# A change to a kernel

A Trainium2 kernel in raw Bass for eight cores. Each change is traced through the code before it is run; then its result is given, and at the end why.

## The inputs

From the reference program:

~~~python
kernel_name = 'mk_decoder_preln_d2_seqx_r8_5ab0f9'
~~~

The reference program's inputs, by name, type and shape, before any split over the cores:

~~~text
x: float32 [2, 256, 512]
ctx_4096: float32 [2, 512, 512]
L0_attn_Wq: float32 [512, 512]
L0_attn_bq: float32 [512]
L0_attn_Wk: float32 [256, 512]
L0_attn_bk: float32 [256]
L0_attn_Wv: float32 [256, 512]
L0_attn_bv: float32 [256]
L0_xattn_x1_scale: float32 [1]
L0_xattn_x1_zp: float32 [1]
L0_xattn_x2_scale: float32 [1]
L0_xattn_x2_zp: float32 [1]
L0_ffn_W: float32 [512, 512]
L0_ffn_b: float32 [512]
L1_attn_w_qkv: float32 [1536, 512]
L1_attn_b_qkv: float32 [1536]
L1_attn_w_out: float32 [512, 512]
L1_attn_b_out: float32 [512]
L1_xattn_Wq: float32 [512, 4096]
L1_xattn_Wk: float32 [512, 1024]
L1_xattn_Wv: float32 [512, 1024]
L1_xattn_Wo: float32 [4096, 512]
L1_xattn_q_norm_w: float32 [128]
L1_xattn_k_norm_w: float32 [128]
L1_ffn_base_W: float32 [512, 512]
L1_ffn_base_b: float32 [512]
L1_ffn_router_W: float32 [15, 512]
L1_ffn_router_b: float32 [15]
L1_ffn_A: float32 [8, 16, 512]
L1_ffn_B: float32 [8, 512, 16]
L1_ffn_expert_map: int32 [15]
~~~

## The kernel

This version passes the check below. Parts that the changes do not touch are left out, as marked.

~~~python
from contextlib import ExitStack
import numpy as np
import concourse.bass as bass
from concourse import mybir
F32 = mybir.dt.float32
BF16 = mybir.dt.bfloat16
I32 = mybir.dt.int32
ALU = mybir.AluOpType
ACT = mybir.ActivationFunctionType
AX = mybir.AxisListType
CORES = 8
P = 128
D = 512
# ... lines 14 to 16 left out
T = SEQ // P
# ... lines 18 to 21 left out
LN_EPS = 1e-5
ROUND = 12582912.0
NEG = -1.0e30
HD = 16
HG = P // HD
G = D // P
# ... lines 28 to 34 stand in the diff
KT_N = (CTX + SEQ) // P
KEYS = KT_N * P
# ... lines 37 to 51 stand in the diff
    def parts(item):
        return [("part", item, c) for c in range(C)]
    def whole(item):
        return parts(item) + [item]
    def prepare(g, step):
        new, s = g % na == 0, g // na
# ... lines 58 to 66 left out
    if na > 1:
        order += prepare(1, "turn")
    order += extras.get("second", [])
    last = ("project", 1, 1)
    for r in range(3):
        order += [("max", 0, r)] + parts(last)[r:r + 1]
    order += parts(last)[3:] + [last]
# ... lines 74 to 85 stand in the diff
                s, t = (g + 2, 1) if j < 2 else (g + 3, 0)
                item = ("project", s, t) if s < G else item
            fill = parts(item)[2 * (j % 2):2 * (j % 2) + 2] if item else []
            if g + 1 < G and j < 3:
                order.append(("max", g + 1, j))
# ... lines 91 to 101 stand in the diff
                order.append(("turn_att", g - 1))
            if g + 2 < G and j in (split_at, split_at + 1):
                order.extend(prepare(g + 2, "split" if j == split_at else "low"))
# ... lines 105 to 114 stand in the diff
    "first": [("split", 0), ("split", 1)],
    "second": [("split", 2), ("split", 3)],
    (0, 0): [("split", 4)], (0, 1): [("split", 5)], (1, 1): [("quantise_ctx", 0)],
    (1, 3): [("quantise_ctx", 1), ("split", 6)], (2, 0): [("weight_abs",), ("quantise_ctx", 2)],
    (2, 1): [("colsum",), ("weight_sum",), ("split", 7)], (2, 3): [("quantise_w", 0)],
    (3, 1): [("quantise_w", 1)], (3, 3): [("split", 8), ("split", 9)],
# ... lines 121 to 131 left out
STRETCHES = [
# ... lines 133 to 141 left out
def decoder_program(nc, x, m0_scales, ctx_n, ctx_t, a0_w, a0_b, wkv, f0_w, f0_b, a1_w, a1_b, a1_wo, a1_bo,
                    x1_wq, x1_wo, x1_qn, x1_kn, f1_w, f1_b, f1_ar, f1_rb, f1_bt, f1_map, own, out):
    ctx = ExitStack()
    def sb(name, shape, dt=F32):
        return ctx.enter_context(nc.sbuf_tensor(name, shape, dt))
    def sem(name):
        return ctx.enter_context(nc.semaphore(name))
    with ctx:
# ... lines 150 to 155 left out
        ident = sb("ident", [P, P])
# ... lines 157 to 172 left out
        HIGH = sb("HIGH", [P, PIECES * PIECE], BF16)
# ... lines 174 to 176 left out
        late = HIGH[:].bitcast(F32)
# ... lines 178 to 182 left out
        kv = sb("kv", [P, 4 * KVH * KEYS // 2])
        part = KVH * KEYS // 2
        VH, VL = (kv[:, n * part:(n + 1) * part].bitcast(BF16).rearrange("p (k h d) -> p k h d", k=KT_N, h=KVH)
                  for n in (0, 1))
        KTH, KTL = (kv[:, n * part:(n + 1) * part].bitcast(BF16).rearrange("p (h k) -> p h k", h=KVH) for n in (2, 3))
        W0 = kv[:, 0:2 * C * D].rearrange("p (s c m f) -> p s c m f", s=2, c=C, m=4)
# ... lines 189 to 195 stand in the diff
            return room[:, at[0] - n:at[0]]
        W1 = take(G * C * 3 * P).rearrange("p (s c m f) -> p s c m f", s=G, c=C, m=3)
        WO = take(G * D).rearrange("p (g o) -> p g o", g=G)
        brow = take(G * 3 * P)
        nat_at = at[0]
        nat = take(2 * 4 * T * P)
        NAT = nat.rearrange("p (s m n) -> p s m n", s=2, m=4)
        KE = take(2 * T * HG * EXT // 2).bitcast(BF16).rearrange("p (s t e) -> p s t e", s=2, t=T)
# ... lines 204 to 229 stand in the diff
        used = at[0]
        at[0] = 0
        WQ = take(2 * C * D)
        WO1 = take(GQ * D)
        assert at[0] <= G * C * 3 * P
        at[0] = G * C * 3 * P
        wo_more = take(GQ * D)
        PX = take(2 * KEYS).rearrange("p (j k) -> p j k", j=2)
        assert at[0] <= nat_at
        at[0] = nat_at + 2 * 4 * T * P
        wq_more, wo_last = take(C * D), take(GQ * D)
        PXH, PXL = (take(2 * KEYS).bitcast(BF16).rearrange("p (s j k) -> p s j k", s=2, j=2) for _ in range(2))
        PXT = take(6 * 512).bitcast(BF16).rearrange("p (s k a n) -> p s k a n", s=6, k=2, a=2)
        QN = take(2 * 2 * P).rearrange("p (s n) -> p s n", s=2)
# ... lines 244 to 257 stand in the diff
        albb = sb("albb", [P, 3, T * HG], BF16)
        qs = sb("qs", [P, 4])
        qsr = sb("qsr", [P, 2])
        qc = sb("qc", [P, 4])
        qa = sb("qa", [P, T])
# ... lines 263 to 305 left out
        TB = [ctx.enter_context(nc.psum_tensor(f"turn{i}", [P, 512], F32)) for i in range(2)]
        TBb = [b[:].bitcast(BF16) for b in TB]
        Sb = [s.bitcast(BF16) for s in S]
        acc = ctx.enter_context(nc.psum_tensor("acc", [P, 1024], F32))
        OB = [acc[:, 0:512], acc[:, 512:1024]]
# ... lines 311 to 320 left out
        qs_ready, ctx_q, colsum, w_abs, w_sum, w_q = (sem(n) for n in (
# ... lines 322 to 330 left out
        cv_proj, cv_high, cv_low = (sem(f"ctx_v_{n}") for n in ("proj", "high", "low"))
# ... lines 332 to 343 left out
        (g_turned, g_xt, g_lg, g_lgd, g_exp, g_sel, g_selturned, g_selT, g_w, g_wexp, g_h, g_hT, g_y, g_oexp,
         g_out) = (sem(f"f1_{n}") for n in ("turned", "xt", "logits", "logits_max", "exps", "sel", "sel_turned",
                                            "selT", "w", "wexp", "h", "hT", "y", "oexp", "out"))
        class Steps:
# ... lines 348 to 352 left out
            def mark(self, ins):
                self.n += 1
                ins.then_inc(self.s, 1)
# ... lines 356 to 360 left out
            def __call__(self, n):
                return self.sem, self.base + n
        class SelfAttention:
            def __init__(self, n, na, extras, before=None):
                self.na, self.order = na, self_order(na, extras)
# ... lines 366 to 393 stand in the diff
            def high_at(self, item):
                return len(self.highs) - self.highs[::-1].index(item)
            def low_at(self, item):
                return len(self.lows) - self.lows[::-1].index(item)
            def turned_at(self, item):
                return self.turns.index(item) + 1
            def copied_at(self, item):
                on_act = item[0] == "turn_q"
                same = [i for i in self.turns if (i[0] == "turn_q") == on_act]
                return (self.out_act if on_act else self.out_dve)(same.index(item) + 1)
# ... lines 404 to 409 stand in the diff
                    return cv_low, VALUES.index(item[1]) + 1
                if item[0] == "key":
                    return kv_nat, PROJ.index(("proj_k", item[1])) + 1
# ... lines 413 to 422 stand in the diff
        a1 = SelfAttention("a1", 1, A1_EXTRAS, a0)
        PROJ = [i for i in KVSEQ if i[0].startswith("proj")]
        at_inside = len([i for items in STRETCHES[:4] for i in items if i in PROJ])
        PROJ[at_inside:at_inside] = [("proj_k", n) for n in KEYS_INSIDE]
        PROJ_V = [i for i in PROJ if i[0] == "proj_v"]
        def heads(a):
            return a.rearrange("p (n d) -> p n d", d=HD)
        def rows_of(a, first, step=1):
            return a.rearrange("p t (h e d) -> p (t h) e d", h=HG, d=HD)[:, :, first // HD:first // HD + step + 1:step, :]
        def self_pe(pe, s):
            na = s.na
            def ring_free(item):
                n = s.ring.index(item)
                if n >= 2:
                    pe.wait_ge(*s.emptied(s.ring[n - 2]))
                elif s is a1:
                    pe.wait_ge(*kv_emptied(kv_last(n, 4)))
                return n % 2
            def fill_free(f):
                if f >= 2:
# ... lines 443 to 445 left out
                    else:
                        pe.wait_ge(*s.exps(4 * g + r + 1))
            for item in s.order:
                kind = item[0]
                if kind == "part":
                    _, filled, c = item
                    b = ring_free(filled) if c == 0 else s.bank(filled)
                    if filled[0] == "project":
                        _, st, t = filled
                        nw = na + 2
                        if s is a0:
                            pe.wait_ge(s.w_in[st], 16)
# ... lines 458 to 462 left out
                        else:
                            pe.wait_ge(w1_low, st + 1)
# ... lines 465 to 473 left out
                    if c == C - 1:
                        mm.then_inc({"project": s.proj.sem, "value": cv_proj, "key": kv_proj}[filled[0]], 1)
                elif kind in ("turn_k", "turn_q", "turn_m"):
                    b = ring_free(item)
                    n = item[1]
                    if kind == "turn_k":
                        pe.wait_ge(*s.low(s.low_at(("low_k", n))))
                    elif kind == "turn_q":
                        pe.wait_ge(*s.low(s.low_at(("low_q", n))))
                    else:
                        pe.wait_ge(*s.msplit(n + 1))
# ... lines 485 to 491 left out
                elif kind == "max":
                    _, g, r = item
                    f = s.fills.index(item)
                    st = g // na
                    if r == 0:
                        pe.wait_ge(*s.copied_at(("turn_k", st)))
                        pe.wait_ge(*s.copied_at(("turn_q", g)))
                    fill_free(f)
                    qt, w = (0, P) if r == 0 else (1, 2 * P)
# ... lines 501 to 515 left out
                elif kind == "exp":
                    _, g, r = item
                    f = s.fills.index(item)
                    st = g // na
                    if r == 0:
                        pe.wait_ge(*s.copied_at(("turn_m", g)))
# ... lines 522 to 524 left out
                    for bank in banks:
                        nc.tensor.matmul(bank.rearrange("p (n k) -> p n k", n=4)[:, 0:3:2, :], identb[:],
                                         maskk[:].unsqueeze(1).to_broadcast([P, 2, P]), start=True, stop=False)
                    for n, (kt, qt) in enumerate(((0, 0), (0, 1), (1, 1))):
                        for hh, bank in enumerate(banks):
                            rows = slice(hh * EXT, (hh + 1) * EXT)
                            mm = nc.tensor.matmul(bank[:, n * P:(n + 1) * P], KR[rows, st % 2, o + kt * P:o + (kt + 1) * P],
# ... lines 532 to 560 stand in the diff
                elif kind == "out":
                    _, g, t = item
                    if g == 0:
                        fill_free(len(s.fills))
                        pe.wait_ge(bout_in, 32)
                    pe.wait_ge(*s.att(g + 1))
# ... lines 567 to 570 left out
                elif kind == "colsum":
# ... lines 572 to 575 left out
                    mm.then_inc(colsum, 1)
                elif kind == "weight_sum":
                    b = ring_free(item)
                    pe.wait_ge(w_abs, 1)
                    nc.tensor.matmul(TB[b][:, 0:1], ones[:], wab[:], start=True, stop=True).then_inc(w_sum, 1)
        def split_high(act, n):
            act.wait_ge(piece_in[n % STAGES], 16 * (n // STAGES + 1))
            nc.scalar.copy(HIGH[:, n * PIECE:(n + 1) * PIECE], STG[:, n % STAGES, :]).then_inc(piece_high, 1)
        def split_low(pool, n):
            pool.wait_ge(piece_high, n + 1)
            nc.gpsimd.tensor_tensor(LOW[:, n * PIECE:(n + 1) * PIECE], STG[:, n % STAGES, :],
                                    HIGH[:, n * PIECE:(n + 1) * PIECE], ALU.subtract).then_inc(piece_low, 1)
        def load_table(function):
# ... lines 589 to 597 stand in the diff
            pool.wait_ge(w1_high, n + 1)
            nc.gpsimd.tensor_tensor(W1P[n][:, 1], W1[:, n].rearrange("p c m f -> p (c m f)"), W1P[n][:, 0], ALU.subtract
# ... lines 600 to 610 stand in the diff
                    st = item[1]
                    act.wait_ge(*s.nat(T * st + T))
                    if st >= 2:
                        act.wait_ge(*s.turned(s.turned_at(("turn_k", st - 2))))
                    nc.scalar.copy(rows_of(KE[:, st % 2], 0, 2),
# ... lines 616 to 623 stand in the diff
                    if g >= 2:
                        act.wait_ge(*s.turned(s.turned_at(("turn_m", g - 2))))
                    nc.scalar.activation(rows_of(QE[:, g % 2], 0), heads(NAT[:, st % 2, s.queries_of(g)]).unsqueeze(2)
                                         .to_broadcast([P, T * HG, 2, HD]), ACT.Copy, scale=scale).then_inc(s.high.sem, 1)
                elif kind == "turn_q":
                    n = item[1]
                    act.wait_ge(*s.turned(s.turned_at(item)))
                    nc.scalar.copy(QR[:, n % 2, :], TBb[s.bank(item)]).then_inc(s.out_act.sem, 1)
                elif kind == "exp":
                    _, g, r = item
# ... lines 634 to 646 stand in the diff
                    nc.scalar.copy(ATT[:, g, :], TB[s.bank(item)][:, 0:T * P]).then_inc(s.att.sem, 1)
                elif kind == "split":
                    split_high(act, item[1])
                elif kind == "split_w":
                    weights_high(act, item[1])
                elif kind == "table":
                    load_table(ACT.Exp)
                elif kind == "value":
                    n = item[1]
                    act.wait_ge(cv_proj, VALUES.index(n) + 1)
                    act.wait_ge(*a0.proj(G // a0.na * T))
                    value_high(TB[s.bank(item)][:], *CTX_V[n]).then_inc(cv_high, 1)
                elif kind == "key":
                    act.wait_ge(*s.low(s.low_at(("low_q", G - 1))))
                    key_copy(act, ("proj_k", item[1]), TB[s.bank(item)][:])
                elif kind == "key_norm":
# ... lines 663 to 676 stand in the diff
                elif item[0] == "split_w":
                    weights_low(pool, item[1])
                elif item == ("quantise_ctx", 0):
                    pool.wait_ge(ctx_in, 16)
                    pool.wait_ge(qs_ready, 1)
                    nc.gpsimd.tensor_scalar(CXN, CXN, qsr[:, 1:2], qs[:, 3:4], ALU.mult, ALU.add).then_inc(ctx_q, 1)
                elif item == ("quantise_w", 0):
                    pool.wait_ge(small_evac, s.smalls.index(("weight_sum",)) + 1)
# ... lines 685 to 697 stand in the diff
                    _, st, t = item
                    if st == 0 and t == 0:
                        dve.wait_ge(*s.b_in(16))
                    if t == 0 and st >= 2:
                        dve.wait_ge(*s.high(s.high_at(("queries", na * (st - 2) + na - 1))))
                        dve.wait_ge(*s.low(s.low_at(("low_q", na * (st - 2) + na - 1))))
                    dve.wait_ge(*s.proj(T * st + t + 1))
                    row = brow[:, st * nw * P:(st + 1) * nw * P]
                    nc.vector.tensor_tensor(NAT[:, st % 2, 0:nw, t * P:(t + 1) * P],
                                            TB[s.bank(item)][:, 0:nw * P].rearrange("p (m f) -> p m f", m=nw),
                                            row.rearrange("p (m f) -> p m f", m=nw), ALU.add).then_inc(s.nat.sem, 1)
                elif kind == "low_k":
                    st = item[1]
                    if s is a1:
                        ke = KE[:, st % 2].rearrange("p t (h e) -> p (t h) e", h=HG)[:, :, ALI:ALI + 3]
                        steps.mark(nc.vector.tensor_scalar(ke, albb[:].rearrange("p a n -> p n a"), float(0.25 ** st),
                                                           None, ALU.mult))
                    dve.wait_ge(*s.high(s.high_at(("keys", st))))
                    if s is a1:
# ... lines 717 to 724 stand in the diff
                    qe = QE[:, g % 2]
                    steps(nc.vector.memset(qe.rearrange("p t (h e) -> p (t h) e", h=HG)[:, :, MAX:MAX + 2], 0.0))
                    nc.vector.scalar_tensor_tensor(out=rows_of(qe, QLO)[:, :, 0],
                                                   in0=heads(NAT[:, (g // na) % 2, s.queries_of(g)]), scalar=scale,
                                                   in1=rows_of(qe, 0)[:, :, 0], op0=ALU.mult, op1=ALU.subtract
                                                   ).then_inc(s.low.sem, 1)
                elif kind in ("turn_k", "turn_m"):
                    n = item[1]
                    dst = KR if kind == "turn_k" else QR
                    dve.wait_ge(*s.turned(s.turned_at(item)))
                    nc.vector.tensor_copy(dst[:, n % 2, :].bitcast(F32), TB[s.bank(item)][:]).then_inc(s.out_dve.sem, 1)
                elif kind == "max":
                    _, g, r = item
                    f = s.fills.index(item)
                    n, w = (HG, P) if r == 0 else (HG // 2, 2 * P)
                    dst = nmax[:, g % 2, 0, :] if r == 0 else nmax[:, g % 2, 1, (r - 1) * n:r * n]
                    dst = dst.rearrange("p (x e) -> p e x", e=2)
                    dve.wait_ge(*s.scores(f + 1))
                    nc.vector.tensor_reduce(dst, pair[f % 2][:].rearrange("p (e x k) -> p e x k", e=2, k=w), AX.X, ALU.max,
                                            negate=True).then_inc(s.max.sem, 1)
                    if r == 2:
                        rows = QE[:, g % 2].rearrange("p t (h e) -> p t h e", h=HG)
                        dve.wait_ge(*s.max(3 * g + 3))
                        dve.wait_ge(*s.turned(s.turned_at(("turn_q", g))))
# ... lines 749 to 774 stand in the diff
                elif item == ("quantise_ctx", 1):
                    dve.wait_ge(ctx_q, 1)
                    nc.vector.tensor_scalar(CXN, CXN, 0.0, ROUND, ALU.max, ALU.add).then_inc(ctx_q, 1)
                elif item == ("quantise_ctx", 2):
                    dve.wait_ge(ctx_q, 2)
                    nc.vector.tensor_scalar(CXQ[:].rearrange("p k d -> p (k d)"), CXN, ROUND + 255.0, ROUND + 128.0,
                                            ALU.min, ALU.subtract).then_inc(ctx_q, 1)
# ... lines 782 to 784 left out
                elif kind == "weight_abs":
                    dve.wait_ge(fw_in, 16)
                    nc.vector.tensor_reduce(wab[:], FW, AX.X, ALU.add, apply_absolute_value=True).then_inc(w_abs, 1)
                elif kind == "weight_sum":
# ... lines 789 to 791 left out
                    nc.vector.reciprocal(wsc[:, 1:2], wsc[:, 0:1]).then_inc(small_evac, 1)
                    dve.wait_ge(small_evac, s.smalls.index(item) + 1)
                elif kind == "colsum":
                    dve.wait_ge(colsum, 1)
                    nc.vector.tensor_scalar(colb[:], TB[s.bank(item)][:], qc[:, 0:1], qc[:, 1:2], ALU.mult, ALU.add
                                            ).then_inc(small_evac, 1)
                elif kind == "value":
                    n = item[1]
                    dve.wait_ge(cv_high, VALUES.index(n) + 1)
                    value_low(TB[s.bank(item)][:], *CTX_V[n]).then_inc(cv_low, 1)
# ... lines 802 to 822 left out
        KUNITS, VUNITS = CTX_K + LAT_K, CTX_V + LAT_K
        def kv_bank(item):
            return RB[KVSEQ.index(item) % 4]
        def kv_emptied(item):
            kind, n = item
            if kind == "proj_k":
                return kv_nat, PROJ.index(item) + 1
            if kind == "proj_v":
                return kv_vlow, PROJ_V.index(item) + 1
            return kv_ktl, n + 1
        def kv_pe(pe, items):
            for item in items:
                kind, n = item
                at_ = KVSEQ.index(item)
                if at_ >= 4:
                    pe.wait_ge(*kv_emptied(KVSEQ[at_ - 4]))
# ... lines 839 to 847 left out
        def key_copy(act, item, bank=None):
            n = item[1]
            act.wait_ge(kv_proj, PROJ.index(item) + 1)
            if n >= KNS:
                act.wait_ge(kv_turned, n - KNS + 1)
            nc.scalar.copy(KN[:, n % KNS, :], bank if bank is not None else kv_bank(item)).then_inc(kv_nat, 1)
        def key_squares(act, n):
            act.wait_ge(kv_nat, PROJ.index(("proj_k", n)) + 1)
# ... lines 856 to 860 left out
        def kv_act(act, items):
            for item in items:
                kind, n = item
                if kind == "turn_k":
                    kt, half = KUNITS[n]
# ... lines 866 to 869 left out
                else:
# ... lines 871 to 873 left out
                    else:
                        act.wait_ge(kv_proj, PROJ.index(item) + 1)
                        value_high(kv_bank(item), *VUNITS[n]).then_inc(kv_nat, 1)
        def kv_dve(dve, items):
            for item in items:
                kind, n = item
                if kind == "turn_k":
                    kt, half = KUNITS[n]
# ... lines 882 to 886 left out
                elif kind == "proj_v":
                    dve.wait_ge(kv_nat, PROJ.index(item) + 1)
                    value_low(kv_bank(item), *VUNITS[n]).then_inc(kv_vlow, 1)
        def kv_pool(pool, items):
            for kind, n in items:
                if kind == "proj_k":
                    pool.wait_ge(kv_ss, 4 * n + 4)
                    nc.gpsimd.tensor_scalar(ssk[:, n, :], ssk[:, n, :], XD * 1e-6, None, ALU.add).then_inc(kv_eps, 1)
# ... lines 895 to 900 left out
        def ln_stats(dve, n, ready=None, meanwhile=()):
# ... lines 902 to 909 left out
            nc.vector.tensor_scalar(lnve[:], lnmv[:, :, 1], LN_EPS, None, ALU.add).then_inc(ln_var, 1)
# ... lines 911 to 915 left out
        def ln_normalise():
            for t in range(T):
                nc.vector.tensor_scalar(XN[:, t, :], X[:, t, :], lnmv[:, t, 0:1], lnrs[:, t:t + 1], ALU.subtract,
                                        ALU.mult).then_inc(ln_norm, 1)
# ... lines 920 to 929 left out
        def turned_parts_high(act, n):
            for t in range(T):
                act.wait_ge(ln_turned, T * TURNS[n] + t + 1)
                nc.scalar.copy(XTH[:, :, t * P:(t + 1) * P], turned(t)).then_inc(xt_high, 1)
# ... lines 934 to 947 left out
        def kv_last(bank, stretches=len(STRETCHES)):
            return [i for items in STRETCHES[:stretches] for i in items if KVSEQ.index(i) % 4 == bank][-1]
# ... lines 950 to 961 left out
        def _(sp):
# ... lines 963 to 969 left out
            sp.dma_start(W0[:, 0, 0:C // 2], a0_w[0, :, 0:C // 2]).then_inc(a0.w_in[0], 16)
            sp.dma_start(W0[:, 0, C // 2:], a0_w[0, :, C // 2:]).then_inc(a0.w_rest, 16)
            sp.dma_start(brow[:, 0:2 * D], a0_b.partition_broadcast(P)).then_inc(a0.b_in.sem, 16)
            sp.dma_start(qs[:], m0_scales.partition_broadcast(P)).then_inc(scales_in, 16)
            sp.dma_start(W0[:, 1], a0_w[1]).then_inc(a0.w_in[1], 16)
# ... lines 975 to 985 left out
            sp.dma_start(W1[:, 0], a1_w[0]).then_inc(a1.w_in[0], 16)
            piece(6)
            sp.dma_start(W1[:, 1], a1_w[1]).then_inc(a1.w_in[1], 16)
            piece(7)
            sp.dma_start(OWN[:], own).then_inc(own_in, 16)
            for s in range(2, G):
                sp.dma_start(W1[:, s], a1_w[s]).then_inc(a1.w_in[s], 16)
# ... lines 993 to 996 left out
            sp.wait_ge(*a0.nat(G // a0.na * T))
            sp.dma_start(brow[:], a1_b.partition_broadcast(P)).then_inc(a1.b_in.sem, 16)
            sp.dma_start(rbb[:], f1_rb.partition_broadcast(ROWS)).then_inc(f1_small_in, 16)
            sp.dma_start(mapi[:], f1_map).then_inc(f1_small_in, 16)
            sp.wait_ge(*a1.proj(G * T))
# ... lines 1002 to 1004 left out
            sp.wait_ge(*a1.y(T))
# ... lines 1006 to 1009 left out
            for dst, src in ((F1T, f1_w), (AR, f1_ar), (BT, f1_bt), *((f1bb[half], f1_b[cols].partition_broadcast(ROWS))
                                                                     for half, cols in HALVES)):
                sp.dma_start(dst, src).then_inc(late_in, 16)
# ... lines 1013 to 1020 left out
            for half, cols in HALVES:
                sp.dma_start(out[:, cols], OUT[half]).then_inc(out_done, 16)
            sp.wait_ge(out_done, 32)
        @block.gpsimd
        def _(pool):
            nc.gpsimd.memset(onesb[:], 1.0).then_inc(warm, 1)
            nc.gpsimd.memset(ident[:], 0.0).then_inc(zeroed, 1)
# ... lines 1028 to 1035 left out
            nc.gpsimd.tensor_copy(identb[:], ident[:]).then_inc(identb_done, 1)
# ... lines 1037 to 1053 left out
            pool.wait_ge(*a0.proj(G // a0.na * T))
# ... lines 1055 to 1062 left out
            nc.gpsimd.tensor_tensor(X[:], X[:], XN[:], ALU.add).then_inc(rows_set, 1)
# ... lines 1064 to 1082 left out
        def warm_up(n, bank=OB[0]):
# ... lines 1084 to 1087 left out
        def _(pe):
# ... lines 1089 to 1097 left out
            for item in a0.ring[-2:]:
                pe.wait_ge(*a0.emptied(item))
            kv_pe(pe, STRETCHES[0])
            pe.wait_ge(*a0.done(G))
# ... lines 1102 to 1139 left out
            for item in a1.ring[-2:]:
                pe.wait_ge(*a1.emptied(item))
# ... lines 1142 to 1150 left out
            def ring_free(item):
                n = XRING.index(item)
                if n >= 2:
                    pe.wait_ge(*x_emptied(XRING[n - 2]))
                else:
                    pe.wait_ge(*kv_emptied(kv_last(x_bank(item))))
                return x_bank(item)
# ... lines 1158 to 1169 left out
            def turn_q(h):
# ... lines 1171 to 1201 left out
            def probs_v(h, i):
                if i == 0 and h > 0:
                    pe.wait_ge(x_ot, h)
                if h == 0 and i == 0:
                    pe.wait_ge(cv_low, len(VALUES))
                    pe.wait_ge(kv_vlow, PROJ_V.index(("proj_v", 9)) + 1)
                    pe.wait_ge(*kv_emptied(kv_last(2)))
# ... lines 1209 to 1217 left out
            def project_out(h):
                if h == 0:
                    pe.wait_ge(*kv_emptied(kv_last(3)))
# ... lines 1221 to 1269 left out
            for i, (_, cols) in enumerate(HALVES):
                pe.wait_ge(y_evac, i + 1)
                nc.tensor.matmul(own_sum(i), fold[:], YS[:, cols], start=False, stop=True).then_inc(y_fold, 1)
# ... lines 1273 to 1300 left out
            nc.tensor.transpose(TB[0][0:ROUTES, 0:ROWS], selp[:, 0:ROUTES], ident[0:ROWS, 0:ROWS]).then_inc(g_selturned, 1)
# ... lines 1302 to 1304 left out
            nc.tensor.matmul(TB[1][:, 0:ROWS], oexp, selT, start=True, stop=True).then_inc(g_w, 1)
# ... lines 1306 to 1309 left out
        def _(act):
            for t in range(T):
                act.wait_ge(ln_turned, t + 1)
                nc.scalar.copy(XT[:, :, t * P:(t + 1) * P], turned(t)).then_inc(xt_act, 1)
# ... lines 1314 to 1321 left out
            nc.scalar.copy(XQT[:, 0:2, :].rearrange("p c n -> p (c n)"), Sb[2][:, 0:512]).then_inc(m0_xqt_a, 1)
# ... lines 1323 to 1332 left out
            nc.scalar.copy(XQT[:, 0:2, :].rearrange("p c n -> p (c n)"), Sb[2][:, 0:512]).then_inc(f0_xqt_a, 1)
# ... lines 1334 to 1347 left out
            nc.scalar.copy(XTS[:].rearrange("p c n -> p (c n)"), S[3][:, 0:C * ROWS]).then_inc(xts_ready, 1)
            def natural(h):
# ... lines 1350 to 1353 left out
                nc.scalar.copy(QN[:, h % 2, :], q_bank(h)[:, 0:2 * XD]).then_inc(q_nat, 1)
            def turned_high(h):
# ... lines 1356 to 1358 left out
                nc.scalar.copy(QTH[:, h % 2, :], qt_bank(h)[:, 0:2 * P]).then_inc(q_high, 1)
            def exps(h, j):
                act.wait_ge(x_nb, 2 * h + j + 1)
                if h > 0:
                    act.wait_ge(x_lo, 2 * (h - 1) + j + 1)
                nc.scalar.activation(PX[:, j, :], pair[j][:, 0:KEYS], ACT.Exp, bias=xnb[:, h, j:j + 1],
                                     scale=cq[:, h, j:j + 1], accum_out=xsum[:, h, j:j + 1]).then_inc(x_exp, 1)
# ... lines 1366 to 1377 left out
            def heads_out(h):
# ... lines 1379 to 1381 left out
                nc.scalar.copy(OT[:, h % 2, :], OB[0][:, 0:2 * P]).then_inc(x_ot, 1)
# ... lines 1383 to 1416 left out
            for _, cols in HALVES:
                nc.scalar.copy(YS[:, cols], OB[1][:, cols]).then_inc(y_evac, 1)
            act.wait_ge(g_turned, 1)
            nc.scalar.copy(XT1[:].rearrange("p c n -> p (c n)"), S[1][:, 0:C * ROWS]).then_inc(g_xt, 1)
# ... lines 1421 to 1424 left out
            nc.scalar.copy(selT, TB[0][0:ROUTES, 0:ROWS]).then_inc(g_selT, 1)
            act.wait_ge(g_w, 1)
            nc.scalar.mul(wexp, TB[1][:, 0:ROWS], 2.0).then_inc(g_wexp, 1)
        @block.vector
        def _(dve):
# ... lines 1430 to 1459 left out
            dve.wait_ge(*a0.done(G))
# ... lines 1461 to 1463 left out
            nc.vector.tensor_scalar(qb[:], qb[:], -1.0, qs[:, 1:2], ALU.mult, ALU.add).then_inc(m0_affine, 1)
# ... lines 1465 to 1477 left out
            nc.vector.tensor_copy(xqt[:, 256:512], S[3][:, 0:256]).then_inc(m0_xqt_d, 1)
# ... lines 1479 to 1481 left out
            for t in range(T):
                dve.wait_ge(m0_prod, t + 1)
                nc.vector.scalar_tensor_tensor(out=TMP[:, t, :], in0=S[t], scalar=rowc[:, t:t + 1], in1=colb[:],
                                               op0=ALU.add, op1=ALU.add).then_inc(m0_y, 1)
                dve.wait_ge(m0_y, 2 * t + 1)
                nc.vector.scalar_tensor_tensor(out=X[:, t, :], in0=TMP[:, t, :], scalar=qc[:, 2:3], in1=X[:, t, :],
                                               op0=ALU.mult, op1=ALU.add).then_inc(m0_y, 1)
# ... lines 1489 to 1563 left out
            def probs_low(h, j):
                dve.wait_ge(x_hi, 2 * h + j + 1)
                dve.wait_ge(x_ri, 2 * h + j + 1)
                nc.vector.scalar_tensor_tensor(out=PXL[:, h % 2, j, :], in0=PX[:, j, :], scalar=xri[:, h, j:j + 1],
                                               in1=PXH[:, h % 2, j, :], op0=ALU.mult, op1=ALU.subtract).then_inc(x_lo, 1)
# ... lines 1569 to 1636 left out
def laid_out(inputs):
# ... lines 1638 to 1644 left out
    half = [slice(i * P, (i + 1) * P) for i in range(4)]
# ... lines 1646 to 1693 left out
~~~

## The check

Each version is built for the chip and then run in the instruction-level simulator with its race detector on. The run must end, and the outputs must be finite and agree with the reference within bounds. A version can fail by a data race, a semaphore race, a deadlock, NaN or inf, wrong values, a read of memory that it has not written, or a refusal by the build. The simulator fills memory that was never written with NaN and refuses most reads of bytes that still belong to an earlier tile.

## Change 1, to the kernel above

~~~diff
--- before.py
+++ after.py
@@ -28,7 +28,7 @@
 SCALE0 = float(1.0 / np.sqrt(np.float32(32)))
 SCALE1 = 0.25
 RING = 4
-LAG = 3
+LAG = 2
 XD = 128
 KVH = 8
 GQ = 4
@@ -37,15 +37,14 @@
 NE = 8
 RANK = 16
 ROUTES = 2 * NE - 1
+ROOM = 24320
 PIECE = 1024
 PIECES = 10
 STAGES = 4
 KNS = 3
 EXT = 64
 KHI, KLO, QLO, ALI, MAX = 0, HD, 2 * HD, 3 * HD, 3 * HD + 3
-VW = 2 * HD + 1
-SOON = 2 * (HG // 2)
-LOW_ON_DVE = tuple(range(4 * G - 5, 4 * G, 2))
+VW = 32
 def self_order(na, extras):
     order = []
     split_at = 0 if na > 1 else 2
@@ -74,12 +73,9 @@
     if na == 1:
         order += prepare(1, "split") + prepare(1, "low") + whole(("project", 2, 0))
     order += [("turn_m", 0)] + (prepare(1, "turn") if na == 1 else []) + extras.get("start", [])
-    late = []
     for g in range(G):
         if g > 0:
             order.append(("turn_m", g))
-        order += late
-        late = []
         for j in range(HG // 2):
             item = extras.get(("fill", g, j // 2))
             if na == 1:
@@ -91,11 +87,14 @@
             order.append(("exp", g, j))
             order.extend(fill[:1])
             if item and j % 2:
-                late = [item] if item[0] == "value" and (g, j) == (G - 2, HG // 2 - 1) else []
-                order.extend(fill[1:] + ([] if late else [item]))
+                order.extend(fill[1:] + [item])
             q = 4 * g + j - LAG
-            if q >= 0:
-                order.append(("pv", q // 4, q % 4))
+            if q >= 0 and q % 2:
+                order.append(("pv", q // 4, q % 4 // 2))
+            if q >= 0 and q % 4 == 3:
+                order.append(("gather", q // 4))
+            if q >= 4 and q % 4 == 0:
+                order.append(("turn_o", q // 4 - 1))
             if item and j % 2 == 0:
                 order.extend(fill[1:])
             if j == 3 and na == 1 and 0 < g < G - 1:
@@ -105,10 +104,12 @@
             order.extend(extras.get((g, j), []))
         if g + 2 < G:
             order.extend(prepare(g + 2, "turn"))
-    ends = [("pv", q // 4, q % 4) for q in range(4 * G - LAG, 4 * G)]
+    ends = [("pv", G - 1, 1), ("gather", G - 1)]
     if na == 1:
-        ends = (ends[:1] + [("out", 0, t) for t in range(T)] + [("turn_att", G - 2)] + ends[1:] + [("out", 1, t) for t in range(T)] +
-                [("out", 2, 0), ("turn_att", G - 1), ("out", 2, 1)] + [("out", G - 1, t) for t in range(T)])
+        ends = ([("out", 0, t) for t in range(T)] + [("turn_att", G - 2)] + ends + [("out", 1, t) for t in range(T)] +
+                [("turn_o", G - 1), ("out", 2, 0), ("out", 2, 1), ("turn_att", G - 1)] + [("out", G - 1, t) for t in range(T)])
+    else:
+        ends = ends + [("turn_o", G - 1)]
     order.extend(ends)
     return order
 A0_EXTRAS = {
@@ -189,7 +190,7 @@
         CXN = kv[:, 4096:4096 + CT * D]
         STG = kv[:, 6144:6144 + STAGES * PIECE].rearrange("p (s n) -> p s n", s=STAGES)
         FW = kv[:, 10240:10240 + C * D]
-        room = sb("room", [P, 24128])
+        room = sb("room", [P, ROOM])
         at = [0]
         def take(n):
             at[0] += n
@@ -204,26 +205,23 @@
         QE = take(2 * T * HG * EXT // 2).bitcast(BF16).rearrange("p (s t e) -> p s t e", s=2, t=T)
         KR = take(2 * 512).bitcast(BF16).rearrange("p (s n) -> p s n", s=2)
         QR = take(2 * 512).bitcast(BF16).rearrange("p (s n) -> p s n", s=2)
-        VX = take(3 * T * HG * (VW + 1) // 2).bitcast(BF16).rearrange("p (s a e) -> p s a e", s=3, e=VW + 1)
+        VX = take(3 * T * HG * VW).rearrange("p (s a e) -> p s a e", s=3, e=VW)
         WID = 3 * P
         pe32 = take(RING * 2 * WID)
         PE32 = pe32.rearrange("p (r h k) -> p r h k", r=RING, h=2)
-        peh = take(RING * WID)
-        PEH = peh.bitcast(BF16).rearrange("p (r h k) -> p r h k", r=RING, h=2)
-        pel = take(RING * WID)
-        PEL = pel.bitcast(BF16).rearrange("p (r h k) -> p r h k", r=RING, h=2)
+        quant = take(T * D)
+        OTS = quant[:, 0:HG // 4 * T * P]
         SET = C * 3 * P
-        assert SET == RING * WID
         W1P = [w.bitcast(BF16).rearrange("p (a n) -> p a n", a=2)
-               for w in (pel, *(room[:, n * SET:(n + 1) * SET] for n in range(G - 1)))]
+               for w in (take(SET), *(room[:, n * SET:(n + 1) * SET] for n in range(G - 1)))]
         att = take(G * T * P)
         ATT = att.rearrange("p (g n) -> p g n", g=G)
         CXQ = att.bitcast(BF16).rearrange("p (k d) -> p k d", k=CT)
         AT = take(T * P).rearrange("p (t f) -> p t f", t=T)
         TMP = pe32[:, 0:T * D].rearrange("p (t d) -> p t d", t=T)
         GEL = pe32[:, T * D:2 * T * D].rearrange("p (t d) -> p t d", t=T)
-        XQ = peh[:, 0:T * D // 2].bitcast(BF16).rearrange("p (t d) -> p t d", t=T)
-        xqt = peh[:, T * D // 2:T * D]
+        XQ = quant[:, 0:T * D // 2].bitcast(BF16).rearrange("p (t d) -> p t d", t=T)
+        xqt = quant[:, T * D // 2:T * D]
         XQT = xqt.bitcast(BF16).rearrange("p (c n) -> p c n", c=C)
         KN = nat[:, 0:KNS * D].rearrange("p (s d) -> p s d", s=KNS)
         SQJ = nat[:, KNS * D:KNS * D + 4 * P].rearrange("p (s d) -> p s d", s=4)
@@ -244,14 +242,13 @@
         QTH, QTL = (take(2 * P).bitcast(BF16).rearrange("p (s n) -> p s n", s=2) for _ in range(2))
         OT = take(2 * 2 * P).rearrange("p (s n) -> p s n", s=2)
         XTS = take(C * ROWS).rearrange("p (c n) -> p c n", c=C)
-        assert max(at[0], used) <= 24128, (at[0], used)
+        assert max(at[0], used) <= ROOM, (at[0], used)
         WQs = [WQ[:, 0:C * D], WQ[:, C * D:2 * C * D], wq_more]
         WOs = [WO1, wo_more, wo_last]
         WQs = [w.rearrange("p (c f) -> p c f", c=C) for w in WQs]
         WOs = [w.rearrange("p (h f) -> p h f", h=GQ) for w in WOs]
         nmax = sb("nmax", [P, 2, 2, HG])
         rinv = sb("rinv", [P, T * HG])
-        olow = sb("olow", [P, T * HG, HD])
         osc = sb("osc", [P, T, P])
         posk = sb("posk", [P, T])
         albf = sb("albf", [P, 1, T * HG])
@@ -366,28 +363,27 @@
                 self.w_in = [sem(f"{n}_w_in{i}") for i in range(G // na)]
                 self.w_rest = sem(f"{n}_w_rest") if na > 1 else None
                 sets = G // na
-                ends = {"b_in": 16, "proj": T * sets, "nat": T * sets, "high": 2 * sets + G, "low": 2 * sets + G,
+                ends = {"b_in": 16, "proj": T * sets, "nat": T * sets, "high": 2 * sets + G, "low": sets + G,
                         "turned": sets + 2 * G, "out_act": G, "out_dve": sets + G, "scores": 7 * G, "max": 3 * G,
-                        "msplit": G, "exps": 4 * G, "phigh": 4 * G, "plow": 4 * G - len(LOW_ON_DVE), "plow_dve": len(LOW_ON_DVE), "pv": 4 * G, "o": G, "done": G,
+                        "msplit": G, "exps": 4 * G, "pv": 2 * G, "gathered": G, "o_turned": G, "o": G, "done": G,
                         "att_turned": 0, "att": 0, "y": 0}
                 self.counts = {}
                 for w, end in ends.items():
                     old = before.counts[w] if before else None
                     self.counts[w] = Count(old.sem if old else sem(f"attention_{w}"), old.end if old else 0, end)
                 (self.proj, self.nat, self.high, self.low, self.turned, self.out_act, self.out_dve, self.scores,
-                 self.max, self.msplit, self.exps, self.phigh, self.plow, self.plow_dve, self.pv, self.o, self.done, self.att_turned,
+                 self.max, self.msplit, self.exps, self.pv, self.gathered, self.o_turned, self.o, self.done, self.att_turned,
                  self.att, self.y, self.b_in) = (self.counts[w] for w in (
                      "proj", "nat", "high", "low", "turned", "out_act", "out_dve", "scores", "max", "msplit",
-                     "exps", "phigh", "plow", "plow_dve", "pv", "o", "done", "att_turned", "att", "y", "b_in"))
-                kinds = ("turn_k", "turn_q", "turn_m", "turn_att", "colsum", "weight_sum")
+                     "exps", "pv", "gathered", "o_turned", "o", "done", "att_turned", "att", "y", "b_in"))
+                kinds = ("turn_k", "turn_q", "turn_m", "turn_o", "turn_att", "colsum", "weight_sum")
                 self.ring = [i[1] if i[0] == "part" else i for i in self.order
                              if i[0] in kinds or (i[0] == "part" and i[2] == 0)]
                 self.fills = [i for i in self.order if i[0] in ("max", "exp")]
                 self.turns = [i for i in self.order if i[0] in ("turn_k", "turn_q", "turn_m")]
                 self.highs = [i for i in self.order for _ in range(2 if i[0] == "keys" else 1)
                               if i[0] in ("keys", "queries")]
-                self.lows = [i for i in self.order for _ in range(2 if i[0] == "low_k" else 1)
-                             if i[0] in ("low_k", "low_q")]
+                self.lows = [i for i in self.order if i[0] in ("low_k", "low_q")]
                 self.smalls = [i for i in self.order if i[0] in ("colsum", "weight_sum")]
             def bank(self, item):
                 return self.ring.index(item) % 2
@@ -404,6 +400,8 @@
             def emptied(self, item):
                 if item[0] == "project":
                     return self.nat(T * item[1] + item[2] + 1)
+                if item[0] == "turn_o":
+                    return self.o(item[1] + 1)
                 if item[0] == "turn_att":
                     return self.att(item[1] + 1)
                 if item[0] == "value":
@@ -413,10 +411,6 @@
                 if item in self.smalls:
                     return small_evac, self.smalls.index(item) + 1
                 return self.copied_at(item)
-            def low_done(self, q):
-                if q in LOW_ON_DVE:
-                    return self.plow_dve(LOW_ON_DVE.index(q) + 1)
-                return self.plow(q + 1 - sum(i < q for i in LOW_ON_DVE))
             def queries_of(self, g):
                 return 2 + g % self.na
         a0 = SelfAttention("a0", 2, A0_EXTRAS)
@@ -532,29 +526,38 @@
                                                   QR[rows, g % 2, o + qt * P:o + (qt + 1) * P], start=False, stop=(n == 2))
                     mm.then_inc(s.scores.sem, 1)
                 elif kind == "pv":
-                    _, g, r = item
-                    q = 4 * g + r
-                    if r == 0 and g > 0:
-                        pe.wait_ge(*s.o(g))
-                    if s is a1 and q == 0:
-                        for bank in (2, 3):
-                            pe.wait_ge(*kv_emptied(kv_last(bank, 4)))
-                    pe.wait_ge(*s.low_done(q))
-                    for hh in range(2):
-                        h = 2 * r + hh
-                        for qt in range(T):
-                            for kt in range(qt + 1):
-                                o = (qt + kt) * P
-                                v = VX[:, (g // na) % 3, kt * HG + h, 0:VW]
-                                dst = OB[qt][:, h * VW:(h + 1) * VW]
-                                nc.tensor.matmul(dst, PEH[:, q % RING, hh, o:o + P], v, start=(kt == 0), stop=False)
-                                mm = nc.tensor.matmul(dst, PEL[:, q % RING, hh, o:o + P], v, start=False,
-                                                      stop=(kt == qt))
+                    _, g, half = item
+                    st = g // na
+                    if half == 0:
+                        pe.wait_ge(*s.high(s.high_at(("keys", st))))
+                        if g >= 2:
+                            pe.wait_ge(*s.gathered(g - 1))
+                    if s is a1 and half == 0 and g < 2:
+                        pe.wait_ge(*kv_emptied(kv_last(2 + g, 4)))
+                    pe.wait_ge(*s.exps(4 * g + 2 * half + 2))
+                    cols = half * T * P
+                    for kt in range(T):
+                        for j in range(4):
+                            r, hh = 2 * half + j // 2, j % 2
+                            o = kt * 2 * P
+                            mm = nc.tensor.matmul(OB[g % 2][j * VW:(j + 1) * VW, cols + kt * P:cols + T * P],
+                                                  VX[:, st % 3, kt * HG + 4 * half + j, :],
+                                                  PE32[:, (4 * g + r) % RING, hh, o:o + (T - kt) * P],
+                                                  start=(kt == 0), stop=(kt == T - 1))
                     mm.then_inc(s.pv.sem, 1)
+                elif kind == "turn_o":
+                    g = item[1]
+                    b = ring_free(item)
+                    pe.wait_ge(*s.gathered(g + 1))
+                    for t in range(T):
+                        for half in range(2):
+                            mm = nc.tensor.transpose(TB[b][:, (2 * t + half) * P:(2 * t + half + 1) * P],
+                                                     OTS[:, (half * T + t) * P:(half * T + t + 1) * P], ident[:])
+                    mm.then_inc(s.o_turned.sem, 1)
                 elif kind == "turn_att":
                     g = item[1]
                     b = ring_free(item)
-                    pe.wait_ge(*s.done(g + 1))
+                    pe.wait_ge(*s.o(g + 1))
                     for t in range(T):
                         mm = nc.tensor.transpose(TB[b][:, t * P:(t + 1) * P], AT[:, t, :], ident[:])
                     mm.then_inc(s.att_turned.sem, 1)
@@ -589,9 +592,7 @@
             nc.scalar.activation(tabled[:], neghalf[:, 0:1], function).then_inc(table_in, 1)
         def weights_high(act, n):
             act.wait_ge(a1.w_in[n], 16)
-            if n == 0:
-                act.wait_ge(*a0.pv(4 * G))
-            else:
+            if n > 0:
                 act.wait_ge(w1_low, n)
             nc.scalar.copy(W1P[n][:, 0], W1[:, n].rearrange("p c m f -> p (c m f)")).then_inc(w1_high, 1)
         def weights_low(pool, n):
@@ -600,11 +601,6 @@
                                     ).then_inc(w1_low, 1)
         def self_act(act, s, scale):
             na = s.na
-            def high(q):
-                act.wait_ge(*s.exps(q + 1))
-                if q >= RING:
-                    act.wait_ge(*s.pv(q - RING + 1))
-                nc.scalar.copy(PEH[:, q % RING], PE32[:, q % RING]).then_inc(s.phigh.sem, 1)
             for item in s.order:
                 kind = item[0]
                 if kind == "keys":
@@ -616,8 +612,8 @@
                                    heads(NAT[:, st % 2, 0]).unsqueeze(2).to_broadcast([P, T * HG, 2, HD])
                                    ).then_inc(s.high.sem, 1)
                     if st >= 3:
-                        act.wait_ge(*s.pv(4 * na * (st - 2)))
-                    nc.scalar.copy(VX[:, st % 3, :, HD:2 * HD], heads(NAT[:, st % 2, 1])).then_inc(s.high.sem, 1)
+                        act.wait_ge(*s.pv(2 * na * (st - 2)))
+                    nc.scalar.copy(VX[:, st % 3, :, 0:HD], heads(NAT[:, st % 2, 1])).then_inc(s.high.sem, 1)
                 elif kind == "queries":
                     g = item[1]
                     st = g // na
@@ -634,13 +630,15 @@
                     q, f = 4 * g + r, s.fills.index(item)
                     act.wait_ge(*s.scores(f + 1))
                     if q >= RING:
-                        act.wait_ge(*s.low_done(q - RING))
+                        act.wait_ge(*s.pv((q - RING) // 2 + 1))
                     nc.scalar.activation(PE32[:, q % RING], pair[f % 2][:].rearrange("p (h k) -> p h k", h=2)[:, :, 0:WID],
                                          ACT.Exp).then_inc(s.exps.sem, 1)
-                    if 1 <= q <= SOON:
-                        high(q - 1)
-                    if q >= SOON:
-                        high(q)
+                elif kind == "gather":
+                    g = item[1]
+                    act.wait_ge(*s.pv(2 * g + 2))
+                    if g > 0:
+                        act.wait_ge(*s.o_turned(g))
+                    nc.scalar.copy(OTS[:], OB[g % 2]).then_inc(s.gathered.sem, 1)
                 elif kind == "turn_att":
                     g = item[1]
                     act.wait_ge(*s.att_turned(g + 1))
@@ -663,14 +661,7 @@
                     key_squares(act, item[1])
         def self_pool(pool, s):
             for item in s.order:
-                if item[0] == "exp" and 4 * item[1] + item[2] not in LOW_ON_DVE:
-                    q = 4 * item[1] + item[2]
-                    if q >= RING:
-                        pool.wait_ge(*s.pv(q - RING + 1))
-                    pool.wait_ge(*s.phigh(q + 1))
-                    nc.gpsimd.tensor_tensor(PEL[:, q % RING], PE32[:, q % RING], PEH[:, q % RING],
-                                            ALU.subtract).then_inc(s.plow.sem, 1)
-                elif item[0] == "key_norm":
+                if item[0] == "key_norm":
                     kv_pool(pool, [("proj_k", item[1])])
                 elif item[0] == "split":
                     split_low(pool, item[1])
@@ -685,13 +676,6 @@
                     nc.gpsimd.tensor_scalar(FW, FW, wsc[:, 1:2], ROUND, ALU.mult, ALU.add).then_inc(w_q, 1)
         def self_dve(dve, s, scale, steps):
             na, nw = s.na, s.na + 2
-            accv = acc[:].rearrange("p (t n) -> p t n", t=T)[:, :, 0:HG * VW].rearrange("p t (h e) -> p t h e", h=HG)
-            olow4 = olow[:].rearrange("p (t h) d -> p t h d", t=T)
-            def probs_low(q):
-                dve.wait_ge(*s.pv(q - RING + 1))
-                dve.wait_ge(*s.phigh(q + 1))
-                nc.vector.tensor_tensor(PEL[:, q % RING], PE32[:, q % RING], PEH[:, q % RING],
-                                        ALU.subtract).then_inc(s.plow_dve.sem, 1)
             for item in s.order:
                 kind = item[0]
                 if kind == "project":
@@ -717,8 +701,6 @@
                         steps.wait()
                     nc.vector.tensor_tensor(rows_of(KE[:, st % 2], KLO)[:, :, 0], heads(NAT[:, st % 2, 0]),
                                             rows_of(KE[:, st % 2], KHI)[:, :, 0], ALU.subtract).then_inc(s.low.sem, 1)
-                    nc.vector.tensor_tensor(VX[:, st % 3, :, 0:HD], heads(NAT[:, st % 2, 1]),
-                                            VX[:, st % 3, :, HD:2 * HD], ALU.subtract).then_inc(s.low.sem, 1)
                 elif kind == "low_q":
                     g = item[1]
                     dve.wait_ge(*s.high(s.high_at(("queries", g))))
@@ -749,26 +731,19 @@
                         steps(nc.vector.tensor_copy(rows[:, :, :, MAX], nmax[:, g % 2]))
                         nc.vector.tensor_tensor(rows[:, :, :, MAX + 1], nmax[:, g % 2], rows[:, :, :, MAX],
                                                 ALU.subtract).then_inc(s.msplit.sem, 1)
-                elif kind == "pv" and 4 * item[1] + item[2] + 2 in LOW_ON_DVE and item[2] < 3:
-                    probs_low(4 * item[1] + item[2] + 2)
-                elif kind == "pv" and item[2] == 3:
+                elif kind == "turn_o":
                     g = item[1]
-                    dve.wait_ge(*s.pv(4 * g + 4))
-                    steps.mark(nc.vector.reciprocal(rinv[:].rearrange("p (t h) -> p t h", t=T), accv[:, :, :, 2 * HD]))
-                    steps(nc.vector.tensor_copy(olow4, accv[:, :, :, 0:HD]))
-                    nc.vector.tensor_tensor(olow4, accv[:, :, :, HD:2 * HD], olow4, ALU.add).then_inc(s.o.sem, 1)
-                    if 4 * g + 5 in LOW_ON_DVE:
-                        probs_low(4 * g + 5)
-                    dve.wait_ge(*s.o(g + 1))
+                    o_turned = TB[s.bank(item)][:].rearrange("p (n e) -> p n e", e=VW)
+                    dve.wait_ge(*s.o_turned(g + 1))
+                    steps(nc.vector.reciprocal(rinv[:], o_turned[:, :, HD]))
                     if s is a1 and g > 0:
                         dve.wait_ge(*s.att_turned(g))
                     dst = AT if s is a1 else osc[:]
-                    div = nc.vector.tensor_tensor(dst.rearrange("p t (h d) -> p (t h) d", h=HG), olow[:],
-                                                  rinv[:].unsqueeze(2).to_broadcast([P, T * HG, HD]), ALU.mult)
-                    if s is a1:
-                        div.then_inc(s.done.sem, 1)
-                    else:
-                        steps(div)
+                    nc.vector.tensor_tensor(dst.rearrange("p t (h d) -> p (t h) d", h=HG), o_turned[:, :, 0:HD],
+                                            rinv[:].unsqueeze(2).to_broadcast([P, T * HG, HD]), ALU.mult
+                                            ).then_inc(s.o.sem, 1)
+                    if s is a0:
+                        dve.wait_ge(*s.o(g + 1))
                         f0 = (g % na) * 2 * P + (g // na) * P
                         nc.vector.tensor_tensor(X[:, :, f0:f0 + P], X[:, :, f0:f0 + P], osc[:], ALU.add
                                                 ).then_inc(s.done.sem, 1)
~~~

### Trace

1. The hunks in order:
   - LAG goes 3→2, VW goes 33→32, ROOM=24320, SOON and LOW_ON_DVE go.
   - `self_order`: the `late` deferral goes; `pv` becomes two halves per group; `gather` and `turn_o` items appear; the ends are reordered.
   - Room: VX becomes fp32 [P,3,16,32]; peh and pel go; `quant`, `OTS` and a private W1P[0] appear; XQ/xqt move to `quant`; `olow` goes.
   - Counts: phigh, plow, plow_dve go; gathered and o_turned come; low is one per `low_k`; pv is 2G.
   - PE: `pv` writes OB[g % 2] in 32-partition strips; `turn_o` is new; `turn_att` waits on `o`.
   - ACT: `weights_high(0)` loses its pv wait; VX goes to columns 0:HD; the exp ring wait changes; `gather` is new.
   - Pool and DVE: the low parts go; the division moves to `turn_o`.

2. Space, with T=2, C=G=4, RING=4. W1 6144, WO 2048, brow 1536 give nat_at 9728. NAT 2048 → 11776. KE, QE, KR, QR at 1024 each → 15872. VX 3·16·32=1536 → 17408. pe32 3072 → 20480. quant 1024 → 21504. W1P[0] 1536 → 23040. att 1024 → 24064. AT 256 → 24320, exactly ROOM. The room grows 768 bytes and `olow` frees 1024, so the total shrinks. The second layout has the same sizes as before, and fitted 24128.

3. Order by hand. Exp index 3 gives q=1: pv(0,0). Index 5 gives q=3: pv(0,1), gather 0. Index 6 gives q=4: turn_o 0. Index 7: pv(1,0). Index 13 (g=3, j=1): pv(2,1), gather 2. Index 14: turn_o 2. Index 15: pv(3,0). The ends hold pv(3,1), gather 3 and turn_o 3. Every half, gather and turn appears exactly once, matching pv 2G and o G.

4. PE32 ring. Can exp overwrite a slot still being read? `act.wait_ge(*s.pv((q - RING) // 2 + 1))`: q=4 waits pv 1, the half holding probabilities 0 and 1; q=6 waits pv 2; q=15 waits pv 6, which is pv(2,1) holding 11. That half precedes PE's exp item 14. The half waits `exps(4g+2half+2)`; pv(3,1) waits 16. No cycle forms, and the slot is protected.

5. The product. Exp stores blocks (0,0),(0,1),(1,1). For kt=0, `o`=0 with 256 columns goes to cols..cols+256; for kt=1, `o`=256 with 128 columns goes to cols+128. Head = 2r+hh = 4half+j, the row chosen from VX. Operands are both fp32, stationary 128×32, output partitions 32j, N≤256, within one bank.

6. Do the four `start=True` matmuls clear one another? The Trainium skill's PSUM page states that clearing is per bank × 32-partition quadrant. Strip j owns quadrant j. All kt=0 matmuls come first, then kt=1 accumulates on set bits in its own quadrant. Half 1's start clears half 0's bits only, after its sums are complete; data stays. Column tiles may share a bank. Values are right.

7. OB reuse. pv(2,0) waits gathered(1), which is gather 0, on the same bank; pv(3,0) waits gathered(2). In a1, g=0 and g=1 wait `kv_last(2 + g, 4)`, the users of banks 2 and 3. After a0, the kv products may write OB: turn_o 3 made PE wait gathered(4) first. The half-1 read race is excluded because gather waits pv(2g+2).

8. OTS. Gather g>0 waits o_turned(g), the transposes of g-1, and turn_o waits gathered(g+1). OTS shares words with XQ: a0's last read comes before `o` and `done`, and the m0 quantised rows come after; a1's gather follows the f0 results through X, norm, projection and scores. Shapes: 512 columns copied from a 512-column bank.

9. Turned layout. Block (2t+half) of TB receives slice (half·T+t), so column = (t·8+4half+j)·32+e. `rearrange("p (n e)")` gives n = t·HG+h, matching `dst`. Column HD is the sum. One PSUM input per DVE op, with rinv in SBUF.

10. TB ring. `emptied(turn_o)` is `o`, incremented by the final reader of the bank; the reciprocal is waited through `steps`. At j=2 a fill's part 0 precedes turn_o, whose bank is the other one. turn_o's predecessor by two is already emptied, and the next ring item comes after the fill's item. For a0 at g=2: weight_sum, fill, turn_o 1, then turn_m 3, which waits the value; without `late`, the value is emptied in order beforehand. At the end turn_o 3 waits for turn_m 3, the ring item before turn_o 2, and `a0.ring[-2:]` covers both turns.

11. a1 deadlock check. turn_att 0 (g=1, j=3) follows turn_o 0 (g=1, j=2). DVE's turn_o 3 waits att_turned(3), and turn_att 2 stands earlier in the ends. Out 0 needs fill 26, exp 14, which needs pv 6, already issued. ACT meets turn_att 2 before gather 3, as PE does. No circular wait. AT is protected by the att_turned wait. In a0, DVE waits o(g+1) before reading osc.

12. Counts. `low_k` increments once and `lows` lists it once; `keys` still increments high twice. VX set 3 waits pv(2), group 0's halves. a1.done is no longer incremented; the visible waits use a0.done only, and `turn_att` moved to `o`.

13. Removed waits. `a0.pv(4G)` guarded pel; W1P[0] now overlaps only later cross-attention buffers (PXT, QN, QTH, QTL), written after a1's projections through PE's completion order. The plow wait also tied PE to Pool's earlier work. Does that matter for VX's constants? Columns 16..31 need a 1.0 at 16 and something written at 17..31, and the initialising line is left out. A fill of the whole VX serves both widths, and then ACT's copy already has to be ordered after it, which pv inherits through `high`. A line tied to the old index 32 would not fit the new width of 32. The printed lines do not decide this.

14. Forecast: space, rings, banks and index maps close. The riskiest new access is the VX read of columns 16..31, whose writer is unseen; among visible ones it is the OB reuse, closed by `pe.wait_ge(*s.gathered(g - 1))`. No visible fault is found, so the version should pass, with an unwritten or unordered VX column as the main residual risk.

Verdict before the run: it passes the check (chance of passing: 71 in 100).

### Result

The version passed the check. It also gave the right result on a Trainium2 chip.

## Why change 1 passed

A near version deadlocked:

~~~text
DeadlockException: Deadlock detected!
simulate(): machine quiescent with 20 timeline(s) still parked — deadlock:
  core 0 I-179: parked on SemWait { wait: SyncWait { sync_type: semaphore, id: 114, ant_name: Some("piece_high"), wait_mode: sem_ge_imm, wait_value: Some(9), wait_reg: None }, receive_overhead_ns: 35 }
  core 0 I-2899: parked on SemWait { wait: SyncWait { sync_type: semaphore, id: 234, ant_name: Some("attention_scores"), wait_mode: sem_ge_imm, wait_value: Some(25), wait_reg: None }, receive_overhead_ns: 4 }
[cut]
~~~

From that version to this one:

~~~diff
--- before.py
+++ after.py
@@ -74,10 +74,7 @@
         order += prepare(1, "split") + prepare(1, "low") + whole(("project", 2, 0))
     order += [("turn_m", 0)] + (prepare(1, "turn") if na == 1 else []) + extras.get("start", [])
-    late = []
     for g in range(G):
         if g > 0:
             order.append(("turn_m", g))
-        order += late
-        late = []
         for j in range(HG // 2):
             item = extras.get(("fill", g, j // 2))
@@ -91,6 +88,5 @@
             order.extend(fill[:1])
             if item and j % 2:
-                late = [item] if item[0] == "value" and (g, j) == (G - 2, HG // 2 - 1) else []
-                order.extend(fill[1:] + ([] if late else [item]))
+                order.extend(fill[1:] + [item])
             q = 4 * g + j - LAG
             if q >= 0 and q % 2:
~~~

The easiest place to break was the two-bank ring of `TB` around the last context-value fill of a0. With `turn_o` added, the ring runs: fill part at g=2, j=2, then `("turn_o", 1)`, then `("turn_m", 3)`. PE's `ring_free` makes `turn_m` 3 wait for `s.emptied(s.ring[n - 2])`, here the value fill, which is `cv_low`. DVE follows `s.order`, so `value_low` must stand before `turn_m` 3. `order.extend(fill[1:] + [item])` puts it there.

The near version deferred that item through `late`, past `("turn_m", 3)`. DVE then waits for `turn_m` 3 to be turned before doing `value_low`, and PE waits for `value_low` before turning: a cycle.

The message fits. Through g=2 there are 24 fills (12 max, 12 exp), so `attention_scores` at 25 is exp(3,0), likely ACT's wait. PE cannot issue it without `copied_at(("turn_m", 3))`. `piece_high` at 9 is likely Pool's `split_low(8)`, whose split comes later on ACT, at (3, 3). Neither line names PE or DVE, so the pair is read from the code.

In the old kernel no `turn_o` stood between, so `turn_m` 3 came one place after the fill in the ring and did not wait for it. The ring rule is the code's own.

The trace in hindsight. The forecast was right. Step 10 decided it: it listed fill, `turn_o` 1, `turn_m` 3, saw that the last waits for the value, and noted that without `late` the value is emptied beforehand. It did not spell out the DVE half of the cycle. Step 13 left open who writes VX columns 16 to 31, a left-out line; the simulator run settles that they are written and ordered there, and the correct chip result shows the values were right in that run. Step 8 on XQ and step 13 on the reuse of W1P[0] also rested partly on unprinted lines; the race detector reported nothing on them.

To carry over. When a new item joins a two-bank ring, find for each later item the one two places back, and check that every engine that empties that bank meets the emptying before the item that waits for it.
